# A change to a kernel

A Trainium2 kernel in raw Bass for eight cores. Each change is traced through the code before it is run; then its result is given, and at the end why.

## The inputs

From the reference program:

~~~python
kernel_name = 'mk_seq_postln_d1_jaxref_1024_2b0b7f'
~~~

The reference program's inputs, by name, type and shape, before any split over the cores:

~~~text
L0_attn_x: float32 [4, 4096, 1024]
L0_attn_W_in: float32 [1024, 3072]
L0_attn_b_in: float32 [3072]
L0_attn_k0: float32 [1, 1024, 128]
L0_attn_k1: float32 [1, 1024, 128]
L0_attn_gamma: float32 [1024]
L0_attn_beta: float32 [1024]
L0_attn_W_out: float32 [1024, 1024]
L0_attn_b_out: float32 [1024]
L0_ffn_norm1_w: float32 [1024]
L0_ffn_w1: float32 [4096, 1024]
L0_ffn_act_scale: float32 [1]
L0_ffn_act_bias: float32 [1]
L0_ffn_norm2_w: float32 [4096]
L0_ffn_w2: float32 [1024, 4096]
~~~

## The kernel

This version passes the check below. Parts that the changes do not touch are left out, as marked.

~~~python
import numpy as np
import ml_dtypes
import concourse.bass as bass
import concourse.mybir as mybir
from concourse.bass_utils import run_bass_kernel_spmd
F32 = mybir.dt.float32
BF16 = mybir.dt.bfloat16
F16 = mybir.dt.float16
F8 = mybir.dt.float8e4
OP = mybir.AluOpType
ACT = mybir.ActivationFunctionType
AX = mybir.AxisListType.X
BFnp = ml_dtypes.bfloat16
D = 1024
OPROJ = 3072
HID = 4096
KS = 128
TILE = 128
NHALO = 2
NT = 16
NALL = NHALO + NT
NWELEM = float(HID * D)
LEAD = 8
def _host_consts():
    t = np.arange(256)[:, None]
    f = np.arange(128)[None, :]
    turn = t * (f + 0.5)
    def wrap(p):
        p = np.mod(p, 256.0)
        p = np.where(p >= 128.0, p - 256.0, p)
        return np.where(p == -128.0, 0.0, p)
# ... lines 32 to 36 left out
    def __init__(self, nc):
        self.nc = nc
        self.base = (nc.sbuf_base + 31) // 32 * 32
        self.total = nc.sbuf_top - self.base
        self.cur = 0
    def alloc(self, name, shape, dtype):
        per_part = int(np.prod(shape[1:])) * mybir.dt.size(dtype)
        off = (self.cur + 31) // 32 * 32
        self.cur = off + per_part
        assert self.cur <= self.total, \
            f"SBUF arena overflow at {name}: {self.cur} > {self.total}"
        return self.nc.alloc_sbuf_tensor_at(name, shape, dtype,
                                            offset=self.base + off)
def build_nc():
    nc = bass.Bass("TRN2", target_bir_lowering=False)
    def din(name, shape, dtype=F32):
        return nc.dram_tensor(name, shape, dtype, kind="ExternalInput").ap()
# ... lines 54 to 70 left out
    out_d = nc.dram_tensor("out", [NT * TILE, D], F32, kind="ExternalOutput").ap()
    sc_w2 = nc.dram_tensor("sc_w2", [128, 16 * D], F8, kind="Internal").ap()
    sc_nw2 = nc.dram_tensor("sc_nw2", [1, HID], BF16, kind="Internal").ap()
    sc_xp = nc.dram_tensor("sc_xp", [NT * TILE, D], BF16, kind="Internal").ap()
    ar = Arena(nc)
    A = ar.alloc
# ... lines 77 to 80 left out
    hm_s = A("hm_s", [128, NHALO], F32)
    gamma_s = A("gamma_s", [128, 8], F32)
    beta_s = A("beta_s", [128, 8], F32)
    cc = A("cc", [128, 4], F32)
    asab = A("asab", [128, 2], F32)
    wsum = [A(f"wsum{i}", [128, 32], F32) for i in range(2)]
    wq = [A(f"wq{i}", [128, 4], F32) for i in range(2)]
    ln = {p: A("ln" + p, [128, 5 * NALL], F32) for p in "12"}
    stat = A("stat", [128, 8 * NT], F32)
    ch = A("ch", [128, 8 * 2 * NT], F32)
# ... lines 91 to 97 left out
    o_wg = ar.cur
    Wg = [A(f"Wg{g}", [128, 8 * D], BF16) for g in range(3)]
    o_wo = ar.cur
    Wo = A("Wo", [128, 8 * D], BF16)
# ... lines 102 to 146 left out
    ar.cur = o_xr
    xp_t = [None] + [A(f"xp{i}", [128, D], BF16) for i in (1, 2)]
    out_t = [A(f"outb{i}", [128, D], F32) for i in range(2)]
    t1 = A("t1", [128, D], F32)
    xq1 = A("xq1", [128, D], BF16)
    xp_t[0] = A("xp0", [128, D], BF16)
# ... lines 153 to 161 left out
    def xr_b(j):
        return xr_head[j] if j < 3 else xr_own[(j - 3) % 6]
    def v_b(j):
        return v_head[j] if j < 5 else v_own[(j - 5) % 3]
    def xnT_b(j):
        return xnT_head[j] if j < 5 else xnT_own[(j - 5) % 4]
    from contextlib import ExitStack
    ctx = ExitStack()
    ps = [ctx.enter_context(nc.psum_tensor(f"ps{i}", [128, 1024], F32)) for i in range(4)]
    psT = [p.bitcast(BF16) for p in ps]
    def sem(name):
        return ctx.enter_context(nc.semaphore(name))
    def sems(name, n):
        return [sem(f"{name}{i}") for i in range(n)]
    from concourse.hw_specs import get_activation_tables
    sin_set = exp_set = None
    for _i, _funcs in enumerate(get_activation_tables(nc.m.arch).values()):
        fs = set(_funcs)
        if sin_set is None and ACT.Sin in fs:
            sin_set = _i
        if exp_set is None and {ACT.Identity, ACT.Square, ACT.Relu, ACT.Abs, ACT.Sign,
                                ACT.Ln, ACT.Exp}.issubset(fs):
            exp_set = _i
    MAGIC = 12582912.0
# ... lines 186 to 188 left out
    def half(i, h):
        return ps[i][:, h * 512:(h + 1) * 512]
# ... lines 191 to 193 left out
    gb_in, orow_ld = sem("gb_in"), sem("orow_ld")
    beta_set, beta_mm, wg_set = sem("beta_set"), sem("beta_mm"), sems("wg_set", 3)
    wo_in = sem("wo_in")
    stg_in = sems("stg_in", 5)
# ... lines 198 to 221 left out
    xnh_set, xnTh_set = sem("xnh_set"), sem("xnTh_set")
    sin_done, st1_set, st2_set, job_done, w2a_done = (sem(n) for n in (
        "sin_done", "st1_set", "st2_set", "job_done", "w2a_done"))
    sq1_set, rs1_set, relu_set, relu2_set, sq2_set, rs2_set = (sem(n) for n in (
        "sq1_set", "rs1_set", "relu_set", "relu2_set", "sq2_set", "rs2_set"))
    xnT_set, y2T_set, xq1T_set, xq2T_set = (sem(n) for n in (
        "xnT_set", "y2T_set", "xq1T_set", "xq2T_set"))
    st3_set, on_set = sem("st3_set"), sem("on_set")
    ones_set, xn_set, xg_set, xadd_set, xpo_set, h_set = (sem(n) for n in (
        "ones_set", "xn_set", "xg_set", "xadd_set", "xpo_set", "h_set"))
    rounded, w2_rounded = (sem(n) for n in ("rounded", "w2_rounded"))
    NJ = 112
    def job(k):
        return ("sum", 0, k) if k < 32 else ("sum", 1, k - 32) if k < 64 else \
            ("round", 0, k - 64) if k < 96 else ("keep", 1, k - 80)
    def jobs_of(i):
        return (8 * (i - 3), 8 * (i - 2)) if i < 17 else (NJ, NJ)
    def kept(k):
        return kept_out[k % 2], 16 * ((k - 96) // 2 + 1)
    mean_step = {8: 0, 13: 1}
    def w_piece(w, n):
        if w == 0:
            c, dc = divmod(n, 8)
            return (w1_t[dc * 128:(dc + 1) * 128, c * 1024:(c + 1) * 1024],
                    wq1[:, dc * HID + c * 1024:dc * HID + (c + 1) * 1024])
        return (w2_t[n * 128:(n + 1) * 128, :],
                (wq2a, wq2b)[n // 16][:, (n % 16) * D:(n % 16 + 1) * D])
    def has_v(i):
        return LEAD - 1 <= i and i + 1 < NALL
    ring = [("filt", 0), ("filt", 1), ("t1", 0), ("filt", 2), ("filt", 3), ("t1", 1), ("row", 0),
            ("v", 0), ("t1", 2), ("v", 1), ("t1", 3), ("row", 3), ("v", 2), ("t1", 4), ("v", 3),
            ("t1", 5), ("v", 4), ("t1", 6), ("v", 5), ("t1", 7), ("v", 6), ("row", 1), ("v", 7)]
    for i in range(1, NALL):
        ring += [("f1re", i), ("f1im", i), ("x1", i)]
        ring += [("row", 2)] if i == 2 else []
        ring += [("t2", i - 2)] if i >= 4 else []
        ring += [("v", i + 1)] if has_v(i) else []
        ring += [("i1", i)]
        ring += [("f2re", i - 1), ("f2im", i - 1)] if i >= 3 else []
        ring += [("o", i - 2)] if i >= 4 else []
        ring += [("x2", i - 1)] if i >= 3 else []
        ring += [("mean", mean_step[i])] if i in mean_step else []
        ring += [("t1", i + 2)] if LEAD <= i + 2 < NALL else []
        ring += [("i2", i - 1)] if i >= 3 else []
    ring += [("f2re", 17), ("f2im", 17), ("t3", 0), ("x2", 17), ("t2", 16), ("up", 0), ("i2", 17),
             ("o", 16), ("up", 1), ("t2", 17), ("up", 2), ("t3", 1), ("up", 3), ("o", 17)]
    slot = {use: n % 4 for n, use in enumerate(ring)}
    ring_tail = {slot[use]: use for use in ring[-4:]}
    row_nth = {0: 1, 3: 2, 1: 3, 2: 4}
    def read_out(kind, j):
        return {
            "row": (row_set, row_nth.get(j, 0)), "filt": (k_set, j + 1), "v": (v_raw, j + 1),
            "x1": (x1_set, j), "x2": (x2_set, j - 1),
            "f1re": (re1_set, j), "f1im": (P1_set, 4 * j),
            "f2re": (re2_set, j - 1), "f2im": (P2_set, 4 * j - 4),
            "i1": (y1_set, j), "i2": (y2_set, j - 1), "o": (r_set, j - 1),
            "mean": (scale_set, 3 * j + 1), "up": (relu_set, j + 1),
            "t1": xnT_ready(j), "t2": (y2T_set, j - 1), "t3": (xq1T_set, j + 1),
        }[kind]
    def up_slot(t, c):
        return slot["up", c] if t == 0 else c % 2
    def down_slot(t):
        return 2 if t < NT - 1 else 0
    turns = []
    for _t in range(1, NT):
        turns += [(_t - 1, 0), (_t - 1, 1), (_t - 1, 2), (_t - 1, 3)]
        turns += [(_t + 1, None)] if _t + 1 < NT else []
    turns += [(NT - 1, c) for c in range(4)]
    def turn_half(t, c):
        return psT[3][:, D * (turns.index((t, c)) % 2):D * (turns.index((t, c)) % 2) + D]
    def xn_ready(j):
        return (xnh_set, j + 1) if j < LEAD else (xn_set, j - LEAD + 1)
    def xnT_ready(j):
        return (xnTh_set, j + 1) if j < LEAD else (xnT_set, j - LEAD + 1)
    def xr_landed(j):
        return (xr_in[6 + j], 16) if j < 3 else (xr_in[(j - 3) % 6], 16 * ((j - 3) // 6 + 1))
    def xp_landed(t):
        return xp_in[t % 3], 16 * (t // 3 + 1)
    def lncol(pre, j, k):
        return ln[pre][:, 5 * j + k:5 * j + k + 1]
    def col(buf, n, t, i):
        return buf[:, n * t + i:n * t + i + 1]
    def xsrc(j):
        return x_halo[j * TILE:(j + 1) * TILE, :] if j < NHALO else \
            x_own[(j - NHALO) * TILE:(j - NHALO + 1) * TILE, :]
    def tensor_program(e):
        def pair(kind, j):
            n = ring.index((kind, j))
            if n >= 4:
                e.wait_ge(*read_out(*ring[n - 4]))
            return slot[kind, j]
        def row_beta(g):
            i = pair("row", g)
            if g == 0:
                e.wait_ge(beta_set, 1)
            else:
                e.wait_ge(win_in[g], 128)
            for c in range(8):
                if g == 0:
                    e.wait_ge(wv_in[c], 16)
                for h in range(2):
                    mm = e.matmul(half(i, h), beta_b[:, c * 128:(c + 1) * 128],
                                  Wg[g][:, c * D + h * 512:c * D + (h + 1) * 512],
                                  start=(c == 0), stop=False)
                mm.then_inc(beta_mm, 1)
        def row_bias(g):
            if g == 3:
                i = pair("row", g)
                e.wait_ge(orow_ld, 16)
            else:
                i = slot["row", g]
            if g == 0:
                e.wait_ge(ones_set, 2)
                e.wait_ge(row_ld, 16)
            for h in range(2):
                src = row_in[:, g * D + h * 512:g * D + (h + 1) * 512] if g < 3 else \
                    orow_in[:, h * 512:(h + 1) * 512]
                mm = e.matmul(half(i, h), ones_row[:], src, start=(g == 3), stop=True)
            mm.then_inc(row_mm, 1)
        def filters(k):
            e.wait_ge(kT_in[k], 16)
            e.wait_ge(sin_done, 1)
            for n in range(2):
                i = pair("filt", 2 * k + n)
                for h in range(2):
                    mm = e.matmul(half(i, h), sine[:, n * 128:(n + 1) * 128],
                                  kT[k][:, h * 512:(h + 1) * 512], start=True, stop=True)
                mm.then_inc(filt_mm, 1)
        def project(kind, j, g, done):
            i = pair(kind, j)
            for h in range(2):
                for c in range(8):
                    mm = e.matmul(half(i, h), xnT_b(j)[:, c * 128:(c + 1) * 128],
                                  Wg[g][:, c * D + h * 512:c * D + (h + 1) * 512],
                                  start=(c == 0), stop=(c == 7))
            mm.then_inc(done, 1)
        def turn(half_ps, src, done):
            for c in range(8):
                mm = e.transpose(half_ps[:, c * 128:(c + 1) * 128],
                                 src[:, c * 128:(c + 1) * 128], ident[:])
            mm.then_inc(done, 1)
        def turn_xn(j):
            i = pair("t1", j)
            if j == 0:
                e.wait_ge(ident_in, 16)
            e.wait_ge(*xn_ready(j))
            turn(psT[i][:, 0:D], xn[j % 2], xn_turn)
        def turn_y2(j):
            i = pair("t2", j)
            e.wait_ge(y2_set, j - 1)
            turn(psT[i][:, 0:D], y2, y2_turn)
        def turn_free(t, c):
            n = turns.index((t, c))
            if n < 2:
                e.wait_ge(*read_out(*ring_tail[3]))
            else:
                pt, pc = turns[n - 2]
                e.wait_ge(*((xq1T_set, pt + 1) if pc is None else (xq2T_set, 4 * pt + pc + 1)))
        def turn_xq1(t):
            if t < 2:
                half_ps = psT[pair("t3", t)][:, 0:D]
            else:
                half_ps = turn_half(t, None)
                turn_free(t, None)
            e.wait_ge(xq1_set, t + 1)
            turn(half_ps, xq1, xq1_turn)
        def turn_xq2(t, c):
            turn_free(t, c)
            e.wait_ge(xq2_set, 4 * t + c + 1)
            turn(turn_half(t, c), xq2o[c], xq2_turn)
        def proj_v(j):
            if j == 0:
                e.wait_ge(wg_set[0], 8)
            e.wait_ge(*xnT_ready(j))
            project("v", j, 0, v_mm)
        def proj_x1(j):
            if j == 1:
                e.wait_ge(wg_set[1], 8)
            project("x1", j, 1, x1_mm)
        def proj_x2(j):
            if j == NHALO:
                e.wait_ge(wg_set[2], 8)
            project("x2", j, 2, x2_mm)
        def transform(re, im, j, prev, cur, done):
            for kind, a, b in ((re, "f1a", "f1b"), (im, "f2a", "f2b")):
                i = pair(kind, j)
                for h in range(2):
                    s = slice(h * 512, (h + 1) * 512)
                    e.matmul(half(i, h), wf[a], prev[:, s], start=True, stop=False)
                    mm = e.matmul(half(i, h), wf[b], cur[:, s], start=False, stop=True)
                mm.then_inc(done, 1)
        def forward1(j):
            if j == 1:
                e.wait_ge(trig_set, 2)
                e.wait_ge(v_set, 2)
            else:
                e.wait_ge(v_raw, j + 1)
            transform("f1re", "f1im", j, v_b(j - 1), v_b(j), f1_mm)
        def forward2(j):
            e.wait_ge(y1_set, j)
            transform("f2re", "f2im", j, y1[(j - 1) % 3], y1[j % 3], f2_mm)
        def inverse(kind, j, ready, n, done):
            i = pair(kind, j)
            for k, w in enumerate(("i1", "i2")):
                e.wait_ge(ready, n + k + 1)
                for h in range(2):
                    s = slice(h * 512, (h + 1) * 512)
                    mm = e.matmul(half(i, h), wf[w], Pb[k][:, s], start=(k == 0),
                                  stop=(k == 1), skip_group_check=True)
            mm.then_inc(done, 1)
        def project_out(j):
            i = pair("o", j)
            if j == NHALO:
                e.wait_ge(wo_in, 128)
            e.wait_ge(y2T_set, j - 1)
            for h in range(2):
                for c in range(8):
                    mm = e.matmul(half(i, h), y2T[:, c * 128:(c + 1) * 128],
                                  Wo[:, c * D + h * 512:c * D + (h + 1) * 512],
                                  start=(c == 0), stop=(c == 7))
            mm.then_inc(o_mm, 1)
        def mean(w):
            i = pair("mean", w)
            e.wait_ge(tot_set, w + 1)
            e.matmul(ps[i][:, 0:1], ones_sq[:], wq[w][:, 0:1], start=True,
                     stop=True).then_inc(mean_mm, 1)
# ... lines 448 to 460 left out
                    o = dc * HID + c * 1024 + h * 512
                    mm = e.matmul(half(i, h), xq1T[t % 2][:, dc * 128:(dc + 1) * 128],
                                  wq1[:, o:o + 512], start=(dc == 0), stop=(dc == 7))
            mm.then_inc(up_mm, 1)
        def down(t, c):
            i = down_slot(t)
            if c == 0:
                if t == 0:
                    e.wait_ge(*read_out(*ring_tail[2]))
                elif t < NT - 1:
                    e.wait_ge(add_set, t)
                else:
                    e.wait_ge(relu_set, 4 * t + 3)
            if t == 0 and c < 2:
                e.wait_ge(w2a_done, 8 * (c + 1))
            elif t == 0 and c == 2:
                e.wait_ge(wq2b_in, 32)
            e.wait_ge(xq2T_set, 4 * t + c + 1)
            for h in range(2):
                for q in range(8):
                    n = c * 8 + q
                    o = (n % 16) * D + h * 512
                    mm = e.matmul(half(i, h), xq2T[c][:, q * 128:(q + 1) * 128],
                                  (wq2a, wq2b)[n // 16][:, o:o + 512],
                                  start=(c == 0 and q == 0), stop=(c == 3 and q == 7),
                                  skip_group_check=True)
            mm.then_inc(down_mm, 1)
        filters(0)
        turn_xn(0)
        filters(1)
        turn_xn(1)
        row_beta(0)
        proj_v(0)
        turn_xn(2)
        row_bias(0)
        proj_v(1)
        turn_xn(3)
        row_bias(3)
        proj_v(2)
        turn_xn(4)
        proj_v(3)
        turn_xn(5)
        proj_v(4)
        turn_xn(6)
        proj_v(5)
        turn_xn(7)
        proj_v(6)
        row_beta(1)
        row_bias(1)
        proj_v(7)
        for i in range(1, NALL):
            forward1(i)
            proj_x1(i)
            if i == 2:
                row_beta(2)
                row_bias(2)
            if i >= 4:
                turn_y2(i - 2)
            if has_v(i):
                proj_v(i + 1)
            inverse("i1", i, G1_set, 2 * (i - 1), i1_mm)
            if i >= 3:
                forward2(i - 1)
            if i >= 4:
# ... lines 525 to 527 left out
            if i in mean_step:
                mean(mean_step[i])
            if LEAD <= i + 2 < NALL:
                turn_xn(i + 2)
            if i >= 3:
# ... lines 533 to 572 left out
    def vector_program(e):
        for i, val in enumerate((1e-5, 1e-8, -MAGIC)):
            e.memset(cc[:, i:i + 1], val).then_inc(cc_set, 1)
        def row(g):
            dst, scale = (brow[g], 1.0) if g < 3 else (bo, 0.5)
            e.tensor_scalar(dst[:], ps[slot["row", g]][:], scale, None, OP.mult)._wait_ge(
                row_mm, row_nth[g]).then_inc(row_set, 1)
        def beta_cols():
            e.tensor_scalar(beta_b[:].rearrange("p (c r) -> p c r", c=8),
                            beta_s[:].unsqueeze(2).to_broadcast([128, 8, 128]), 1.0, None,
                            OP.mult)._wait_ge(gb_in, 32).then_inc(beta_set, 1)
        def scale_wv():
            for c in range(8):
                w = Wg[0][:, c * D:(c + 1) * D]
                e.tensor_scalar(w, w, gamma_s[:, c:c + 1], None, OP.mult)._wait_ge(
                    beta_mm, c + 1).then_inc(wg_set[0], 1)
        def tables():
            e.tensor_scalar(trig[:, 0:512], sine[:, 0:512], 1.0, None, OP.mult)._wait_ge(
                sin_done, 1).then_inc(trig_set, 1)
            e.tensor_scalar(trig[:, 512:768], sine[:, 512:768], 1.0 / 128.0, None,
                            OP.mult).then_inc(trig_set, 1)
        def filters(k):
            for n in range(2):
                e.tensor_scalar(Ktab[k][n][:], ps[slot["filt", 2 * k + n]][:], 1.0, None,
                                OP.mult)._wait_ge(filt_mm, 2 * k + n + 1).then_inc(k_set, 1)
        def normalise(j):
            if j >= 2:
                e.wait_ge(xn_turn, j - 1)
            e.tensor_scalar(xn[j % 2][:], xr_b(j)[:], lncol("1", j, 3), lncol("1", j, 4), OP.mult,
                            OP.add)._wait_ge(st1_set, 5 * (j + 1)).then_inc(xnh_set, 1)
        def take_xnT(j):
            e.tensor_scalar(xnT_b(j)[:], psT[slot["t1", j]][:, 0:D], 1.0, None, OP.mult)._wait_ge(
                xn_turn, j + 1).then_inc(xnTh_set, 1)
        def eval_v(j):
            if j >= LEAD:
                e.wait_ge(f1_mm, 2 * (j - 2))
            if j == 0:
                e.wait_ge(row_set, 1)
                e.wait_ge(small_in, 48)
            e.tensor_tensor(v_b(j)[:], ps[slot["v", j]][:], brow[0][:], OP.add)._wait_ge(
                v_mm, j + 1).then_inc(v_raw, 1)
            if j < NHALO:
                e.tensor_scalar(v_b(j)[:], v_b(j)[:], hm_s[:, j:j + 1], None, OP.mult)._wait_ge(
                    v_raw, j + 1).then_inc(v_set, 1)
        def eval_x1(j):
            if j >= 2:
                e.wait_ge(y1_set, j - 1)
            if j == 1:
                e.wait_ge(row_set, 3)
            e.tensor_tensor(x1_b[:], ps[slot["x1", j]][:], brow[1][:], OP.add)._wait_ge(
                x1_mm, j).then_inc(x1_set, 1)
        def eval_x2(j):
            if j >= 3:
                e.wait_ge(y2_set, j - 2)
            else:
                e.wait_ge(row_set, 4)
            e.tensor_tensor(x2_b[:], ps[slot["x2", j]][:], brow[2][:], OP.add)._wait_ge(
                x2_mm, j - 1).then_inc(x2_set, 1)
        def take_y2T(j):
            if j > NHALO:
                e.wait_ge(o_mm, j - 2)
            e.tensor_scalar(y2T[:], psT[slot["t2", j]][:, 0:D], 1.0, None, OP.mult)._wait_ge(
                y2_turn, j - 1).then_inc(y2T_set, 1)
        def products(k, j):
            n, mm, done = ((j, f1_mm, P1_set), (j - 1, f2_mm, P2_set))[k]
            copied, summed = ((re1_set, G1_set), (re2_set, G2_set))[k]
            C, I = Ktab[k]
# ... lines 640 to 648 left out
        def products1(j):
            if j == 1:
                e.wait_ge(k_set, 4)
            elif j < 4:
                e.wait_ge(i1_mm, j - 1)
            else:
                e.wait_ge(i2_mm, j - 3)
            products(0, j)
        def products2(j):
            if j < 17:
                e.wait_ge(i1_mm, j + 1)
            else:
                e.wait_ge(i2_mm, 15)
            products(1, j)
        def gate1(j):
            if j >= 4:
                e.wait_ge(f2_mm, 2 * (j - 3))
            e.wait_ge(x1_set, j)
            e.tensor_tensor(y1[j % 3][:], ps[slot["i1", j]][:], x1_b[:], OP.mult)._wait_ge(
                i1_mm, j).then_inc(y1_set, 1)
        def gate2(j):
            if j > NHALO:
                e.wait_ge(y2_turn, j - 2)
            e.wait_ge(x2_set, j - 1)
            e.tensor_tensor(y2[:], ps[slot["i2", j]][:], x2_b[:], OP.mult)._wait_ge(
                i2_mm, j - 1).then_inc(y2_set, 1)
        def residual(j):
            b = xr_b(j)
            e.wait_ge(xadd_set, j - 1)
            e.scalar_tensor_tensor(b[:], b[:], 2.0, ps[slot["o", j]][:], OP.mult,
                                   OP.add)._wait_ge(o_mm, j - 1).then_inc(r_set, 1)
        def mean_a(w):
            e.reduce_sum(wq[w][:, 0:1], wsum[w][:], axis=AX)._wait_ge(
                job_done, 32 * (w + 1)).then_inc(tot_set, 1)
        def mean_b(w):
            i = slot["mean", w]
            e.tensor_scalar(wq[w][:, 2:3], ps[i][:, 0:1], 1.0 / NWELEM, 1e-5, OP.mult,
                            OP.max)._wait_ge(mean_mm, w + 1).then_inc(scale_set, 1)
            e.reciprocal(wq[w][:, 1:2], wq[w][:, 2:3])._wait_ge(
                scale_set, 3 * w + 1).then_inc(scale_set, 1)
            e.tensor_scalar(wq[w][:, 3:4], wq[w][:, 2:3], -1.0, None,
                            OP.mult).then_inc(scale_set, 1)
        n16 = [0]
        chain_n = [0]
        def round_to(dst, src, m_col, ready, k, qs, ds):
            q = q16[n16[0] % 2]
            n16[0] += 1
            e.tensor_scalar(q[:], src, m_col, 1536.0, OP.mult, OP.add)._wait_ge(
                ready, k).then_inc(qs[0], 1)
            e.tensor_scalar(dst[:], q[:], -1536.0, None, OP.add)._wait_ge(*qs).then_inc(ds, 1)
        def scale_chain(t, pre, amax, w, rs_set, m_set):
            rs, c, ic, m, kk = (col(ch, 8, 2 * t + pre, i) for i in range(1, 6))
            n = chain_n[0]
            chain_n[0] += 3
            e.tensor_scalar(c, amax, rs, 1e-5, OP.mult, OP.max)._wait_ge(
                rs_set, 2 * t + 2).then_inc(chain_set, 1)
            e.reciprocal(ic, c)._wait_ge(chain_set, n + 1).then_inc(chain_set, 1)
            e.tensor_scalar(m, ic, rs, 127.0, OP.mult, OP.mult)._wait_ge(
                chain_set, n + 2).then_inc(chain_set, 1)
            e.tensor_scalar(kk, c, wq[w][:, 2:3], 1.0 / 127.0, OP.mult, OP.mult).then_inc(m_set, 1)
        def quant1(t):
            am = col(stat, 8, t, 1)
            if t == 0:
                e.wait_ge(nw1_in, 16)
                e.wait_ge(xpo_set, 12)
            e.tensor_tensor(t1[:], xp_t[t % 3][:], nw1r[:], OP.mult)._wait_ge(
                *xp_landed(t)).then_inc(t1_set, 1)
            e.reduce_max(am, t1[:], axis=AX, apply_absolute_value=True)._wait_ge(
                t1_set, t + 1).then_inc(am1_set, 1)
            e.wait_ge(am1_set, t + 1)
            scale_chain(t, 0, am, 0, rs1_set, m1_set)
            if t >= 1:
                e.wait_ge(xq1_turn, t)
            round_to(xq1, t1[:], col(ch, 8, 2 * t, 4), chain_set, chain_n[0],
                     (q1_set, t + 1), xq1_set)
        def eval_up(t, c):
            u = 4 * t + c
            if u == 0:
                e.wait_ge(nw2_in, 16)
            e.tensor_tensor(t2f[c][:], t2f[c][:], nw2r[:, c * 1024:(c + 1) * 1024],
                            OP.mult)._wait_ge(sq2_set, u + 1).then_inc(t2_set, 1)
            e.reduce_max(col(am2, 4, t, c), t2f[c][:], axis=AX, apply_absolute_value=True)._wait_ge(
                t2_set, u + 1).then_inc(am2_set, 1)
        def quant2(t):
            ss, am = col(stat, 8, t, 2), col(stat, 8, t, 3)
            e.reduce_sum(ss, ss2[:, 4 * t:4 * t + 4], axis=AX)._wait_ge(
                sq2_set, 4 * t + 4).then_inc(acc_set, 1)
            e.reduce_max(am, am2[:, 4 * t:4 * t + 4], axis=AX)._wait_ge(
                am2_set, 4 * t + 4).then_inc(acc_set, 1)
            e.wait_ge(acc_set, 2 * t + 2)
            scale_chain(t, 1, am, 1, rs2_set, m2_set)
        m_ready = [0]
        def round2(t, c):
            u = 4 * t + c
            if c == 0:
                m_ready[0] = chain_n[0]
            if t >= 1:
                e.wait_ge(xq2_turn, u - 3)
            round_to(xq2o[c], t2f[c][:], col(ch, 8, 2 * t + 1, 4), chain_set, m_ready[0],
                     (q2_set, u + 1), xq2_set)
        def add_stats(t):
            i, o = down_slot(t), out_t[t % 2]
            if t >= 2:
                e.wait_ge(out_done[t % 2], 16 * (t // 2))
            else:
                e.wait_ge(xpo_set, 15 + t)
            e.wait_ge(m2_set, t + 1)
            e.scalar_tensor_tensor(o[:], ps[i][:], col(ch, 8, 2 * t + 1, 5), xp_t[t % 3][:],
                                   OP.mult, OP.add)._wait_ge(down_mm, 4 * t + 4).then_inc(
                add_set, 1)
            bs = bnst[:, 12 * (t % 2):12 * (t % 2) + 12]
            e.wait_ge(add_set, t + 1)
            for h in range(2):
                e.bn_stats(bs[:, h * 6:(h + 1) * 6],
                           o[:, h * 512:(h + 1) * 512]).then_inc(bn_set, 1)
            e.bn_aggr(mv3[:, 8 * t:8 * t + 2], bs)._wait_ge(bn_set, 2 * t + 2).then_inc(mv_set, 1)
            e.tensor_scalar(col(mv3, 8, t, 2), col(mv3, 8, t, 0), -1.0, None, OP.mult)._wait_ge(
                mv_set, 2 * t + 1).then_inc(mv_set, 1)
        normalise(0)
        filters(0)
        take_xnT(0)
        normalise(1)
        beta_cols()
        filters(1)
        take_xnT(1)
        normalise(2)
        scale_wv()
        take_xnT(2)
        normalise(3)
        row(0)
        eval_v(0)
        tables()
        take_xnT(3)
        row(3)
        eval_v(1)
        normalise(4)
        take_xnT(4)
        eval_v(2)
        normalise(5)
        take_xnT(5)
        eval_v(3)
        normalise(6)
        take_xnT(6)
        eval_v(4)
        normalise(7)
        take_xnT(7)
        eval_v(5)
        eval_v(6)
        row(1)
        eval_v(7)
        for i in range(1, NALL):
            products1(i)
            eval_x1(i)
            if i == 2:
                row(2)
            if i >= 4:
                take_y2T(i - 2)
            if has_v(i):
                eval_v(i + 1)
            gate1(i)
            if i >= 3:
                products2(i - 1)
            if i == 17:
                quant1(0)
            if i >= 4:
                residual(i - 2)
# ... lines 815 to 827 left out
        take_y2T(17)
        quant1(1)
        eval_up(0, 0)
        eval_up(0, 1)
# ... lines 832 to 834 left out
        for s in range(1, NT + 2):
# ... lines 836 to 847 left out
            if t + 1 < NT:
                quant1(t + 1)
            if t < NT:
                eval_up(t, 2)
                eval_up(t, 3)
    def scalar_program(e):
        def table(sid):
            e.add_instruction(mybir.InstLoadActFuncSet(
                name=nc.get_next_instruction_name(), act_func_set_id=sid, ins=[], outs=[]))
        def ln_stats(pre, j, n, src, done):
            nmu, sq, lnv, rs, nmr = (lncol(pre, j, k) for k in range(5))
            e.activation(lnj[:], src[:], ACT.Identity, scale=-1.0 / D, accum_out=nmu,
                         saturate=False).then_inc(done, 1)
            e.activation(lnj[:], src[:], ACT.Square, bias=nmu, accum_out=sq,
                         saturate=False)._wait_ge(done, 5 * n + 1).then_inc(done, 1)
            e.activation(lnv, sq, ACT.Ln, scale=1.0 / D, bias=eps5)._wait_ge(
                done, 5 * n + 2).then_inc(done, 1)
            e.activation(rs, lnv, ACT.Exp, scale=-0.5)._wait_ge(done, 5 * n + 3).then_inc(done, 1)
            e.activation(nmr, nmu, ACT.Identity, scale=rs)._wait_ge(
                done, 5 * n + 4).then_inc(done, 1)
        def ln1(j):
            e.wait_ge(*xr_landed(j))
            ln_stats("1", j, j, xr_b(j), st1_set)
        def ln2(j):
            e.wait_ge(r_set, j - 1)
            ln_stats("2", j, j - 2, xr_b(j), st2_set)
        def take_xnT(j):
            if j >= 9:
                e.wait_ge(x2_mm, j - 5)
            e.activation(xnT_b(j)[:], psT[slot["t1", j]][:, 0:D], ACT.Identity)._wait_ge(
                xn_turn, j + 1).then_inc(xnT_set, 1)
        def scale_w(g):
            for c in range(8):
                w = Wg[g][:, c * D:(c + 1) * D]
                e.activation(w, w, ACT.Identity, scale=gamma_s[:, c:c + 1])._wait_ge(
                    beta_mm, 8 * g + c + 1).then_inc(wg_set[g], 1)
        def copy_re1(j):
            if 2 <= j < 4:
                e.wait_ge(i1_mm, j - 1)
            elif j >= 4:
                e.wait_ge(i2_mm, j - 3)
            e.activation(Pb[0][:], ps[slot["f1re", j]][:], ACT.Identity)._wait_ge(
                f1_mm, 2 * j - 1).then_inc(re1_set, 1)
        def copy_re2(j):
            if j < 17:
                e.wait_ge(i1_mm, j + 1)
            else:
                e.wait_ge(i2_mm, 15)
            e.activation(Pb[0][:], ps[slot["f2re", j]][:], ACT.Identity)._wait_ge(
                f2_mm, 2 * j - 3).then_inc(re2_set, 1)
        def take_xq1T(t):
            if t == 0:
                e.wait_ge(xpo_set, 13)
            if t >= 2:
                e.wait_ge(up_mm, 4 * (t - 1))
            src = psT[slot["t3", t]][:, 0:D] if t < 2 else turn_half(t, None)
            e.activation(xq1T[t % 2][:], src, ACT.Identity)._wait_ge(
                xq1_turn, t + 1).then_inc(xq1T_set, 1)
        def take_xq2T(t, c):
            if t >= 1:
                e.wait_ge(down_mm, 4 * (t - 1) + c + 1)
            e.activation(xq2T[c][:], turn_half(t, c), ACT.Identity)._wait_ge(
                xq2_turn, 4 * t + c + 1).then_inc(xq2T_set, 1)
        def work(first, end):
            for k in range(first, end):
                kind, w, n = job(k)
                b = stg[k % 5]
                if kind == "sum":
                    e.activation(b[:], b[:], ACT.Abs, accum_out=wsum[w][:, n:n + 1])._wait_ge(
                        stg_in[k % 5], 16 * (k // 5 + 1)).then_inc(job_done, 1)
                else:
                    if kind == "round" and n == 0:
                        e.wait_ge(x2_mm, 4)
                        e.wait_ge(xpo_set, 1)
                    if k >= 98:
                        e.wait_ge(*kept(k - 2))
                    dst = w_piece(w, n)[1] if kind == "round" else kept_w[k % 2][:]
                    e.activation(dst, b[:], ACT.Sign, bias=nmagic,
                                 saturate=False)._wait_ge(rounded, k - 63).then_inc(job_done, 1)
        def w2_sign(n):
            if n == 0:
                e.wait_ge(v_mm, NALL)
            e.activation(w_piece(1, n)[1], stg[(NJ + n) % 5][:], ACT.Sign, bias=nmagic,
                         saturate=False)._wait_ge(w2_rounded, n + 1).then_inc(w2a_done, 1)
        def quant1(t):
            lnv, rs = (col(ch, 8, 2 * t, i) for i in (0, 1))
            if t == 0:
                e.wait_ge(x1_set, 17)
            else:
                e.wait_ge(sq1_set, t)
            e.activation(xpsq[:], xp_t[t % 3][:], ACT.Square, accum_out=col(stat, 8, t, 0))._wait_ge(
                *xp_landed(t)).then_inc(sq1_set, 1)
            e.activation(lnv, col(stat, 8, t, 0), ACT.Ln, scale=1.0 / D, bias=eps8)._wait_ge(
                sq1_set, t + 1).then_inc(rs1_set, 1)
            e.activation(rs, lnv, ACT.Exp, scale=-0.5)._wait_ge(
                rs1_set, 2 * t + 1).then_inc(rs1_set, 1)
        def relu(t, c):
            u = 4 * t + c
            if c == 0:
                e.wait_ge(m1_set, t + 1)
            if u == 0:
                e.wait_ge(P1_set, 68)
            if u == 1:
                e.wait_ge(P2_set, 64)
            if u >= 2:
                e.wait_ge(h_set, u - 1)
            e.activation(r1s[c % 2][:], ps[up_slot(t, c)][:], ACT.Relu,
                         scale=col(ch, 8, 2 * t, 5))._wait_ge(up_mm, u + 1).then_inc(relu_set, 1)
        def square(t, c):
            u = 4 * t + c
            r = r1s[c % 2]
            e.activation(r[:], r[:], ACT.Square)._wait_ge(relu_set, u + 1).then_inc(relu2_set, 1)
        def power(t, c):
            u = 4 * t + c
            e.wait_ge(*((sq2_set, u) if u else (f1_mm, 34)))
            e.activation(sqj[:], t2f[c][:], ACT.Square, accum_out=col(ss2, 4, t, c))._wait_ge(
                h_set, u + 1).then_inc(sq2_set, 1)
        def quant2(t):
            lnv, rs = (col(ch, 8, 2 * t + 1, i) for i in (0, 1))
            e.activation(lnv, col(stat, 8, t, 2), ACT.Ln, scale=1.0 / HID, bias=eps8)._wait_ge(
                acc_set, 2 * t + 1).then_inc(rs2_set, 1)
            e.activation(rs, lnv, ACT.Exp, scale=-0.5)._wait_ge(
                rs2_set, 2 * t + 1).then_inc(rs2_set, 1)
        def norm(t):
            var, nmu, lnv, rs, nmr = (col(mv3, 8, t, i) for i in range(1, 6))
            o = out_t[t % 2]
            e.activation(lnv, var, ACT.Ln, bias=eps5)._wait_ge(mv_set, 2 * t + 1).then_inc(
                st3_set, 1)
            e.activation(rs, lnv, ACT.Exp, scale=-0.5)._wait_ge(st3_set, 3 * t + 1).then_inc(
                st3_set, 1)
            e.wait_ge(mv_set, 2 * t + 2)
            e.activation(nmr, nmu, ACT.Identity, scale=rs)._wait_ge(st3_set, 3 * t + 2).then_inc(
                st3_set, 1)
            e.activation(o[:], o[:], ACT.Identity, bias=nmr, scale=rs)._wait_ge(
                st3_set, 3 * t + 3).then_inc(on_set, 1)
        e.dma_start(out=ident[:], in_=phase_d[:, 768:896]).then_inc(ident_in, 16)
        e.dma_start(out=gamma_s[:], in_=gamma_t).then_inc(gb_in, 16)
        e.dma_start(out=beta_s[:], in_=beta_t).then_inc(gb_in, 16)
        e.dma_start(out=hm_s[:], in_=hm).then_inc(small_in, 16)
        e.dma_start(out=asab[:, 0:1], in_=as_i[0, :].partition_broadcast(128)).then_inc(small_in, 16)
        e.dma_start(out=asab[:, 1:2], in_=ab_i[0, :].partition_broadcast(128)).then_inc(small_in, 16)
        table(sin_set)
        e.activation(sine[:], phase[:], ACT.Sin, scale=float(np.float32(2.0 * np.pi / 256.0)))._wait_ge(
            phase_in, 16).then_inc(sin_done, 1)
        table(exp_set)
        e.wait_ge(cc_set, 3)
        for j in range(LEAD):
            ln1(j)
        scale_w(1)
        copy_re1(1)
        copy_re1(2)
        scale_w(2)
        for i in range(3, NALL):
            first, end = jobs_of(i)
            copy_re1(i)
            if i >= 5:
                ln2(i - 3)
            if i == 17:
                quant1(0)
            mid = (first + end) // 2
            work(first, mid)
            copy_re2(i - 1)
            if i == 17:
                for n in range(3):
                    w2_sign(n)
            if LEAD <= i + 2 < NALL:
                ln1(i + 2)
            work(mid, end)
            if LEAD <= i + 2 < NALL:
                take_xnT(i + 2)
        copy_re2(17)
        take_xq1T(0)
        ln2(15)
        for n in range(3, 6):
            w2_sign(n)
        ln2(16)
        quant1(1)
        w2_sign(6)
        w2_sign(7)
        relu(0, 0)
        square(0, 0)
        w2_sign(8)
        power(0, 0)
        relu(0, 1)
        square(0, 1)
        w2_sign(9)
        w2_sign(10)
        power(0, 1)
        take_xq1T(1)
        relu(0, 2)
        square(0, 2)
        w2_sign(11)
        w2_sign(12)
        power(0, 2)
        ln2(17)
        relu(0, 3)
        square(0, 3)
        w2_sign(13)
        power(0, 3)
        w2_sign(14)
        w2_sign(15)
        for t in range(1, NT):
            quant2(t - 1)
            relu(t, 0)
            square(t, 0)
            relu(t, 1)
            power(t, 0)
            square(t, 1)
            take_xq2T(t - 1, 0)
            take_xq2T(t - 1, 1)
            power(t, 1)
            relu(t, 2)
            square(t, 2)
            if t >= 2:
                norm(t - 2)
            power(t, 2)
            take_xq2T(t - 1, 2)
            if t + 1 < NT:
                quant1(t + 1)
            relu(t, 3)
            square(t, 3)
            take_xq2T(t - 1, 3)
            if t + 1 < NT:
                take_xq1T(t + 1)
            power(t, 3)
        quant2(NT - 1)
        take_xq2T(NT - 1, 0)
        take_xq2T(NT - 1, 1)
        norm(NT - 2)
        take_xq2T(NT - 1, 2)
        take_xq2T(NT - 1, 3)
        norm(NT - 1)
    def gpsimd_program(e):
        for g in range(3):
            for c in range(8):
                e.dma_start(out=Wg[g][:, c * D:(c + 1) * D],
                            in_=W_in[c * 128:(c + 1) * 128, g * D:(g + 1) * D]).then_inc(
                    wv_in[c] if g == 0 else win_in[g], 16)
            if g == 0:
                e.dma_start(out=row_in[:], in_=b_in).then_inc(row_ld, 16)
                e.dma_start(out=orow_in[:], in_=b_out).then_inc(orow_ld, 16)
                e.memset(ones_row[:], 1.0).then_inc(ones_set, 1)
                e.memset(ones_sq[:], 1.0).then_inc(ones_set, 1)
        def normalise1(j):
            e.wait_ge(xn_turn, j - 1)
            e.tensor_scalar(xn[j % 2][:], xr_b(j)[:], lncol("1", j, 3), lncol("1", j, 4), OP.mult,
                            OP.add)._wait_ge(st1_set, 5 * (j + 1)).then_inc(xn_set, 1)
        def normalise2(j):
            if j > NHALO:
                e.wait_ge(xpo_out, 16 * (j - 2))
            e.tensor_scalar(xpo[:], xr_b(j)[:], lncol("2", j, 3), lncol("2", j, 4), OP.mult,
                            OP.add)._wait_ge(st2_set, 5 * (j - 1)).then_inc(xpo_set, 1)
        def xadd(j):
            if j == NHALO:
                e.wait_ge(row_set, 2)
            b = xr_b(j)
            e.tensor_tensor(b[:], b[:], bo[:], OP.add)._wait_ge(*xn_ready(j)).then_inc(xadd_set, 1)
        def work(first, end):
            for k in range(first, end):
                kind, w, n = job(k)
                b = stg[k % 5]
                if kind != "sum":
                    if n in (0, 16):
                        e.wait_ge(scale_set, 3 * w + 3)
                    e.tensor_scalar(b[:], b[:], wq[w][:, 1:2], MAGIC, OP.mult, OP.add)._wait_ge(
                        stg_in[k % 5], 16 * (k // 5 + 1)).then_inc(rounded, 1)
        def affine(t, c):
            u = 4 * t + c
            if t >= 1:
                e.wait_ge(q2_set, u - 3)
            else:
                e.wait_ge(x2_mm, 16)
            e.tensor_scalar(t2f[c][:], r1s[c % 2][:], asab[:, 0:1], asab[:, 1:2], OP.mult,
                            OP.add)._wait_ge(relu2_set, u + 1).then_inc(h_set, 1)
        def w2_round(n):
            k = NJ + n
            b = stg[k % 5]
            if n == 0:
                e.wait_ge(scale_set, 6)
            e.wait_ge(stg_in[k % 5], 16 * (k // 5 + 1))
            e.tensor_scalar(b[:], b[:], wq[1][:, 1:2], MAGIC, OP.mult, OP.add).then_inc(
                w2_rounded, 1)
        e.dma_start(out=sc_nw2, in_=nw2_r).then_inc(nw2_kept, 16)
        e.wait_ge(filt_mm, 4)
        e.wait_ge(trig_set, 2)
        for c in range(8):
            e.dma_start(out=Wo[:, c * D:(c + 1) * D],
                        in_=W_out[c * 128:(c + 1) * 128, :]).then_inc(wo_in, 16)
        xadd(NHALO)
        for i in range(3, NALL):
            first, end = jobs_of(i)
            mid = (first + end) // 2
            if i == 17:
                e.wait_ge(v_raw, NALL)
                e.dma_start(out=nw1r[:], in_=nw1_r[0, :].partition_broadcast(128)).then_inc(nw1_in, 16)
                for n in range(5):
                    w2_round(n)
            work(first, mid)
            if i >= 5:
                normalise2(i - 3)
            work(mid, end)
            xadd(i)
            if LEAD <= i + 2 < NALL:
                normalise1(i + 2)
        w2_round(5)
        normalise2(15)
        w2_round(6)
        w2_round(7)
        normalise2(16)
        w2_round(8)
        affine(0, 0)
        w2_round(9)
        w2_round(10)
        affine(0, 1)
        w2_round(11)
        w2_round(12)
        affine(0, 2)
        normalise2(17)
        w2_round(13)
        affine(0, 3)
        w2_round(14)
        w2_round(15)
        for t in range(1, NT):
            for c in range(4):
                affine(t, c)
    def sync_program(e):
        def xload(j):
            if j >= 9:
                e.wait_ge(xpo_set, j - 7)
            e.dma_start(out=xr_b(j)[:], in_=xsrc(j)).then_inc(xr_landed(j)[0], 16)
        def xp_store(j):
            e.wait_ge(xpo_set, j - 1)
            e.dma_start(out=sc_xp[(j - NHALO) * TILE:(j - NHALO + 1) * TILE, :],
                        in_=xpo[:]).then_inc(xpo_out, 16)
        def kT_load(k):
            e.dma_start(out=kT[k][:], in_=kT_d[k]).then_inc(kT_in[k], 16)
        def xp_load(t):
            if t == 0:
                e.wait_ge(xpo_set, 12)
            elif t < 3:
                e.wait_ge(xpo_set, 14)
            else:
                e.wait_ge(add_set, t - 2)
            e.wait_ge(xpo_out, 16 * min(t + 1, NT))
            e.dma_start(out=xp_t[t % 3][:],
                        in_=sc_xp[t * TILE:(t + 1) * TILE, :]).then_inc(xp_in[t % 3], 16)
        def load(k):
            w, n = job(k)[1:] if k < NJ else (1, k - NJ)
            e.dma_start(out=stg[k % 5][:], in_=w_piece(w, n)[0]).then_inc(stg_in[k % 5], 16)
        def work(first, end):
            for k in range(first, end):
                e.wait_ge(job_done, k + 1)
                if k >= 96:
                    e.dma_start(out=sc_w2[:, (k - 96) * D:(k - 95) * D],
                                in_=kept_w[k % 2][:]).then_inc(kept_out[k % 2], 16)
                load(k + 5)
        def wq2b_load(h):
            if h == 0:
                e.wait_ge(x1_mm, NALL - 1)
                e.wait_ge(*kept(NJ - 2))
                e.wait_ge(*kept(NJ - 1))
            e.dma_start(out=wq2b[:, 8 * h * D:8 * (h + 1) * D],
                        in_=sc_w2[:, 8 * h * D:8 * (h + 1) * D]).then_inc(wq2b_in, 16)
        def w2_next(first, end):
            for n in range(first, end):
                e.wait_ge(w2a_done, n + 1)
                load(NJ + n + 5)
        def store(t):
            e.wait_ge(on_set, t + 1)
            e.dma_start(out=out_d[t * TILE:(t + 1) * TILE, :], in_=out_t[t % 2][:]).then_inc(
                out_done[t % 2], 16)
# ... lines 1219 to 1224 left out
        for c in range(8):
            e.wait_ge(wv_in[c], 16)
        for j in range(3, 9):
            xload(j)
        e.wait_ge(filt_mm, 4)
        load(0)
        load(1)
        e.wait_ge(row_mm, 4)
        for k in range(2, 5):
            load(k)
        for i in range(3, NALL):
            first, end = jobs_of(i)
            mid = (first + end) // 2
            work(first, mid)
            if 9 <= i + 3 < NALL:
                xload(i + 3)
            if i >= 5:
                xp_store(i - 3)
            if i == 16:
                xp_load(0)
            work(mid, end)
        e.wait_ge(f1_mm, 34)
        e.wait_ge(nw2_kept, 16)
        e.dma_start(out=nw2r[:], in_=sc_nw2[0, :].partition_broadcast(128)).then_inc(nw2_in, 16)
        w2_next(0, 3)
        xp_load(1)
        w2_next(3, 6)
        xp_store(15)
        w2_next(6, 9)
        xp_store(16)
        w2_next(9, 11)
        wq2b_load(0)
        wq2b_load(1)
        xp_store(17)
        for t in range(1, NT):
            if t + 1 < NT:
                xp_load(t + 1)
            if t >= 2:
                store(t - 2)
        store(NT - 2)
        store(NT - 1)
        e.wait_ge(out_done[0], 16 * NT // 2)
        e.wait_ge(out_done[1], 16 * NT // 2)
    with nc.Block() as block:
        @block.sync
        def _(e):
            sync_program(e)
        @block.tensor
        def _(e):
            tensor_program(e)
        @block.vector
        def _(e):
            vector_program(e)
        @block.scalar
        def _(e):
            scalar_program(e)
        @block.gpsimd
        def _(e):
            gpsimd_program(e)
    ctx.close()
    return nc
def kernel(L0_attn_x, L0_attn_W_in, L0_attn_b_in, L0_attn_k0, L0_attn_k1,
           L0_attn_gamma, L0_attn_beta, L0_attn_W_out, L0_attn_b_out,
           L0_ffn_norm1_w, L0_ffn_w1, L0_ffn_act_scale, L0_ffn_act_bias,
           L0_ffn_norm2_w, L0_ffn_w2):
    x = np.ascontiguousarray(np.asarray(L0_attn_x, dtype=np.float32))
    B, T, _ = x.shape
# ... lines 1292 to 1336 left out
~~~

## The check

Each version is built for the chip and then run in the instruction-level simulator with its race detector on. The run must end, and the outputs must be finite and agree with the reference within bounds. A version can fail by a data race, a semaphore race, a deadlock, NaN or inf, wrong values, a read of memory that it has not written, or a refusal by the build. The simulator fills memory that was never written with NaN and refuses most reads of bytes that still belong to an earlier tile.

## Change 1, to the kernel above

~~~diff
--- before.py
+++ after.py
@@ -248,7 +248,7 @@
                 (wq2a, wq2b)[n // 16][:, (n % 16) * D:(n % 16 + 1) * D])
     def has_v(i):
         return LEAD - 1 <= i and i + 1 < NALL
-    ring = [("filt", 0), ("filt", 1), ("t1", 0), ("filt", 2), ("filt", 3), ("t1", 1), ("row", 0),
+    ring = [("filt", 0), ("filt", 1), ("t1", 0), ("t1", 1), ("row", 0), ("filt", 2), ("filt", 3),
             ("v", 0), ("t1", 2), ("v", 1), ("t1", 3), ("row", 3), ("v", 2), ("t1", 4), ("v", 3),
             ("t1", 5), ("v", 4), ("t1", 6), ("v", 5), ("t1", 7), ("v", 6), ("row", 1), ("v", 7)]
     for i in range(1, NALL):
@@ -487,12 +487,12 @@
             mm.then_inc(down_mm, 1)
         filters(0)
         turn_xn(0)
-        filters(1)
         turn_xn(1)
         row_beta(0)
+        filters(1)
         proj_v(0)
+        row_bias(0)
         turn_xn(2)
-        row_bias(0)
         proj_v(1)
         turn_xn(3)
         row_bias(3)
@@ -769,15 +769,15 @@
         take_xnT(0)
         normalise(1)
         beta_cols()
+        take_xnT(1)
+        scale_wv()
+        tables()
+        normalise(2)
         filters(1)
-        take_xnT(1)
-        normalise(2)
-        scale_wv()
+        row(0)
         take_xnT(2)
         normalise(3)
-        row(0)
         eval_v(0)
-        tables()
         take_xnT(3)
         row(3)
         eval_v(1)
@@ -876,11 +876,11 @@
                 e.wait_ge(x2_mm, j - 5)
             e.activation(xnT_b(j)[:], psT[slot["t1", j]][:, 0:D], ACT.Identity)._wait_ge(
                 xn_turn, j + 1).then_inc(xnT_set, 1)
-        def scale_w(g):
+        def scale_w1():
             for c in range(8):
-                w = Wg[g][:, c * D:(c + 1) * D]
+                w = Wg[1][:, c * D:(c + 1) * D]
                 e.activation(w, w, ACT.Identity, scale=gamma_s[:, c:c + 1])._wait_ge(
-                    beta_mm, 8 * g + c + 1).then_inc(wg_set[g], 1)
+                    beta_mm, c + 9).then_inc(wg_set[1], 1)
         def copy_re1(j):
             if 2 <= j < 4:
                 e.wait_ge(i1_mm, j - 1)
@@ -993,26 +993,27 @@
         e.wait_ge(cc_set, 3)
         for j in range(LEAD):
             ln1(j)
-        scale_w(1)
+        scale_w1()
         copy_re1(1)
         copy_re1(2)
-        scale_w(2)
         for i in range(3, NALL):
             first, end = jobs_of(i)
+            a, b, c = (min(first + m, end) for m in (2, 5, 6))
             copy_re1(i)
-            if i >= 5:
-                ln2(i - 3)
+            work(first, a)
+            if LEAD <= i + 2 < NALL:
+                ln1(i + 2)
             if i == 17:
                 quant1(0)
-            mid = (first + end) // 2
-            work(first, mid)
+            work(a, b)
             copy_re2(i - 1)
             if i == 17:
                 for n in range(3):
                     w2_sign(n)
-            if LEAD <= i + 2 < NALL:
-                ln1(i + 2)
-            work(mid, end)
+            work(b, c)
+            if i >= 5:
+                ln2(i - 3)
+            work(c, end)
             if LEAD <= i + 2 < NALL:
                 take_xnT(i + 2)
         copy_re2(17)
@@ -1020,32 +1021,31 @@
         ln2(15)
         for n in range(3, 6):
             w2_sign(n)
-        ln2(16)
-        quant1(1)
-        w2_sign(6)
-        w2_sign(7)
         relu(0, 0)
         square(0, 0)
-        w2_sign(8)
+        w2_sign(6)
+        quant1(1)
         power(0, 0)
+        w2_sign(7)
         relu(0, 1)
         square(0, 1)
+        w2_sign(8)
+        power(0, 1)
+        take_xq1T(1)
         w2_sign(9)
         w2_sign(10)
-        power(0, 1)
-        take_xq1T(1)
         relu(0, 2)
         square(0, 2)
         w2_sign(11)
+        power(0, 2)
         w2_sign(12)
-        power(0, 2)
-        ln2(17)
         relu(0, 3)
         square(0, 3)
         w2_sign(13)
         power(0, 3)
         w2_sign(14)
         w2_sign(15)
+        ln2(16)
         for t in range(1, NT):
             quant2(t - 1)
             relu(t, 0)
@@ -1056,6 +1056,8 @@
             take_xq2T(t - 1, 0)
             take_xq2T(t - 1, 1)
             power(t, 1)
+            if t == 1:
+                ln2(17)
             relu(t, 2)
             square(t, 2)
             if t >= 2:
@@ -1134,6 +1136,10 @@
             e.dma_start(out=Wo[:, c * D:(c + 1) * D],
                         in_=W_out[c * 128:(c + 1) * 128, :]).then_inc(wo_in, 16)
         xadd(NHALO)
+        for c in range(8):
+            w = Wg[2][:, c * D:(c + 1) * D]
+            e.tensor_scalar(w, w, gamma_s[:, c:c + 1], None, OP.mult)._wait_ge(
+                beta_mm, c + 17).then_inc(wg_set[2], 1)
         for i in range(3, NALL):
             first, end = jobs_of(i)
             mid = (first + end) // 2
@@ -1143,33 +1149,33 @@
                 for n in range(5):
                     w2_round(n)
             work(first, mid)
+            if LEAD <= i + 2 < NALL:
+                normalise1(i + 2)
+            work(mid, end)
+            xadd(i)
             if i >= 5:
                 normalise2(i - 3)
-            work(mid, end)
-            xadd(i)
-            if LEAD <= i + 2 < NALL:
-                normalise1(i + 2)
         w2_round(5)
         normalise2(15)
         w2_round(6)
+        affine(0, 0)
         w2_round(7)
-        normalise2(16)
         w2_round(8)
-        affine(0, 0)
-        w2_round(9)
-        w2_round(10)
         affine(0, 1)
-        w2_round(11)
+        for n in range(9, 12):
+            w2_round(n)
+        affine(0, 2)
         w2_round(12)
-        affine(0, 2)
-        normalise2(17)
         w2_round(13)
         affine(0, 3)
         w2_round(14)
         w2_round(15)
+        normalise2(16)
         for t in range(1, NT):
             for c in range(4):
                 affine(t, c)
+                if (t, c) == (1, 1):
+                    normalise2(17)
     def sync_program(e):
         def xload(j):
             if j >= 9:
@@ -1251,14 +1257,15 @@
         w2_next(3, 6)
         xp_store(15)
         w2_next(6, 9)
-        xp_store(16)
         w2_next(9, 11)
         wq2b_load(0)
         wq2b_load(1)
-        xp_store(17)
+        xp_store(16)
         for t in range(1, NT):
             if t + 1 < NT:
                 xp_load(t + 1)
+            if t == 1:
+                xp_store(17)
             if t >= 2:
                 store(t - 2)
         store(NT - 2)
~~~

### Trace

1. Hunks, in the diff's order.
 - `ring` head: the uses at indexes 3 to 6 change order, which moves slots (PSUM pairs `ps0..ps3`).
 - Tensor head: `filters(1)` moves after `row_beta(0)`, and `row_bias(0)` before `turn_xn(2)`.
 - Vector head: `take_xnT(1)`, `scale_wv`, `tables` and `normalise(2)` come before `filters(1)`.
 - `scale_w(g)` becomes `scale_w1`, with wait `c + 9`.
 - Scalar loop: cuts at 2, 5 and 6 jobs; `ln1` earlier, `ln2` later.
 - Scalar tail: `relu(0,0)` before `quant1(1)`; `ln2(16)` after `w2_sign(15)`; `ln2(17)` inside t=1.
 - GpSimd: the scaling of `Wg[2]` is added; `normalise1` earlier, `normalise2` later; tail reordered.
 - Sync: `xp_store(16)` after `wq2b_load`, `xp_store(17)` after `xp_load(2)`.

2. Ring head. The new slots are filt0=0, filt1=1, t1_0=2, t1_1=3, row0=0, filt2=1, filt3=2, v0=3, t1_2=0, v1=1. From index 7 nothing moves. Does each reuse wait for its reader? row0 (n=4) waits `k_set` 1; filt2 waits `k_set` 2; filt3 waits `xnTh_set` 1; v0 waits `xnTh_set` 2; t1_2 waits `row_set` 1; v1 waits `k_set` 3; t1_3 waits `k_set` 4. Each matches the previous holder of its slot, and the tensor calls follow the ring's order, so the wait in `pair` covers each slot.

3. Is there a cycle in the head? Vector runs `normalise(1)`, `beta_cols`, `take_xnT(1)` (xn_turn 2), then `scale_wv`, which needs beta_mm 1..8. Tensor's `row_beta(0)` needs `beta_set` 1 and `k_set` 1, both earlier on Vector. Vector `filters(1)` needs filt_mm 3 and 4, whose matmuls need `xnTh_set` 1, already given. `row(0)` needs row_mm 1: `row_bias(0)` follows `proj_v(0)`, which needs `wg_set[0]` 8 and v0's slot, both given. `take_xnT(2)` needs xn_turn 3, and `turn_xn(2)` needs `row_set` 1, just given. No cycle. row0's open accumulation sits in ps0 while ps1, ps2 and ps3 are written, so no `first_mm` meets its banks. By the Trainium skill's PSUM page, that clearing covers only the bank being written.

4. `tables()` now runs before filt_mm 4. It reads `sine` after `sin_done` and writes `trig`; the `Wo` load still waits both `filt_mm` 4 and `trig_set` 2. Where `trig` lies is among the left-out lines, so nothing follows from that.

5. Weight scaling. `row_beta(0)`, `(1)` and `(2)` give beta_mm 1..8, 9..16 and 17..24. `c + 9` equals the old 8·1+c+1, and `c + 17` is right for g=2. Who orders `gamma_s` and `Wg[2]` for GpSimd? Tensor waited `beta_set` (behind gb_in 32) and `win_in[2]` 128 before those matmuls, so beta_mm carries both. All operands are in SBUF, legal for GpSimd. `proj_x2(2)` waits `wg_set[2]` 8, now met by GpSimd alone.

6. Can GpSimd block there for ever? It waits beta_mm 17, from tensor's loop i=2. That path needs `wg_set[1]` (Scalar), `G1_set` and `v_set` (Vector), and no later GpSimd work. `xadd(2)` lies before it and needs `row_set` 2 and `xnh_set` 3. The wait is reachable.

7. Main loop, question: Sync stops at `xp_store(i-3)` until `normalise2(i-3)`, now the last item of GpSimd's loop i. With first=8(i-3), Sync's `work(first, mid)` has issued loads up to first+8 by then. GpSimd's jobs end at first+7, so its `work(mid, end)` needs no later load. `normalise2(i-3)` needs `ln2(i-3)`, which Scalar reaches after six jobs, first+0..5; their loads are issued too.

8. The kept pieces sharpen it. At i=15, first=96: a=98, b=101, c=102. Scalar job 100 waits `kept(98)` and job 101 waits `kept(99)`; Sync handled 96..99 before its stop. `ln2(12)` follows job 101, so it is reached. Job 102 needs kept(100), stored after the stop opens. i=16 repeats this with 104..109. At i=17 all the cuts are 112 and no job runs. The six-job cut holds.

9. `ln1(i+2)` after two jobs: its data came from `xload(i+2)` in Sync's loop i-1, waiting xpo_set i-5, hence `normalise2(i-4)` at the end of GpSimd's loop i-1. That needs `ln2(i-4)`, given in Scalar's loop i-1. For i=7: `xload(9)` waits xpo_set 2, from `normalise2(3)` in loop 6, after `ln2(3)` in loop 6. `normalise1(i+2)` waits xn_turn i+1, made by tensor's loop i-1. From i = 8, `xadd(i)` writes a row that `normalise1(i)` finished two loops earlier. Nothing points forward.

10. Are the reused rows safe? `xload` still waits `xpo_set, j - 7`; `normalise2` still waits `xpo_out, 16 * (j - 2)`; `xn` reuse still waits `xn_turn, j - 1`. No wait was removed, only moved with its call. st1_set and st2_set still rise in order of j.

11. i=17. Scalar `quant1(0)` needs x1_set 17 and xp0, loaded in Sync's i=16 behind xpo_set 12, met by `normalise2(13)`. Then signs 0..2 use rounds 0..4, then `ln2(14)`, which lets `normalise2(14)` give xpo_set 13 for `take_xq1T(0)`.

12. Tail, w2 chain. Round n≥5 needs load 112+n, issued after w2a_done n-4. Round 5 needs sign 0; `normalise2(15)` needs `ln2(15)`, before sign 3. That frees Sync's `xp_load(1)` (xpo_set 14). `affine(0,0)` comes after round 6, matching `power(0,0)` after sign 6 and `quant1(1)`. Sign 8 needs round 8, load 120, w2a_done 4. Rounds 9..11 need w2a_done 5..7, and signs 3..6 are done. `affine(0,2)` follows round 11, and `power(0,2)` follows sign 11. Rounds 14 and 15 need loads 126 and 127 (w2a_done 10 and 11) from `w2_next(9, 11)`, now with no store in front.

13. Then `ln2(16)`, `normalise2(16)` (xpo_out 224, from xp_store(15)), and xp_store(16) after both wq2b loads. `xp_load(2)` needs xpo_set 14. At t=1, `affine(1,0)` and `affine(1,1)` need q2_set 1 and 2, from `round2(0, ..)`, which needs `quant2(0)` and no `normalise2(17)`. `power(1,1)` precedes `ln2(17)`, then `normalise2(17)` (xpo_out 240, already stored), then `affine(1,2)`. `down(0,2)` needs `wq2b_in` 32, loaded before both moved stores. `xp_load(3)` waits add_set 1, behind xpo_set 15, which is met. No cycle on these lines.

14. Is residual(17) early enough for `ln2(17)`? Its line is left out, but Vector's order there is unchanged and Scalar's wait now comes later.

15. Output buffers over old rows: `add_stats` keeps `xpo_set, 15 + t`, so a late `normalise2(16)` or `(17)` still precedes the writes of `out_t`. The tail's tile buffers (`xq2o`, `xq2T`) written before `ln2(17)` have left-out places; no printed line puts them over live rows.

16. Weighing: no fault was found. The riskiest access is the reused xr row with `normalise2` late in the loop; `xload`'s wait `xpo_set, j - 7` and the six-job cut close it. The forecast is a pass, with the left-out overlays as the remaining doubt.

Verdict before the run: it passes the check (chance of passing: 86 in 100).

### Result

The version passed the check. It also gave the right result on a Trainium2 chip.

## Why change 1 passed

A near version deadlocked:

~~~text
DeadlockException: Deadlock detected!
simulate(): machine quiescent with 15 timeline(s) still parked — deadlock:
  Core 0: DVE waits for PE, PE waits for DVE.
  Core 0: DVE is stuck at I-5839 (TensorScalarPtr, kernel.py:604): xn_turn (Sem164) is 2 and must be >= 3. PE I-683 (Matmult, kernel.py:360) would add 1, but comes 9 instructions after I-674, where PE is stuck; 15 m
~~~

From that version to this one:

~~~diff
--- before.py
+++ after.py
@@ -492,6 +492,6 @@
         filters(1)
         proj_v(0)
+        row_bias(0)
         turn_xn(2)
-        row_bias(0)
         proj_v(1)
         turn_xn(3)
@@ -775,7 +775,7 @@
         normalise(2)
         filters(1)
+        row(0)
         take_xnT(2)
         normalise(3)
-        row(0)
         eval_v(0)
         take_xnT(3)
~~~

The near version broke in the head, around `row 0`. The new `ring` puts `("row", 0)` at index 4 and `("t1", 2)` at index 8, both in slot 0. So `pair("t1", 2)` makes PE wait for `read_out("row", 0)`, which is `row_set` 1. That count comes from Vector's `row(0)`, which waits `row_mm` 1, and `row_mm` 1 comes from PE's `row_bias(0)`.

`row_bias(0)` must therefore precede `turn_xn(2)` on PE, and `row(0)` must precede `take_xnT(2)` on Vector. Here both do. The rule follows from the code: each engine stops at its first unmet wait.

The near version has both pairs reversed. Its message has DVE stuck with `xn_turn` 2, needing 3, which is `take_xnT(2)`, and PE stuck at I-674, nine before the last transpose, I-683. The slot wait, the `xn_ready` wait and eight transposes fit that span, so I-674 is likely the `row_set` wait; the message does not print it. By the code either reversal alone would also close a cycle (not run).

In the starting kernel the same order stood safely: `row 0` was at index 6, slot 2, and `("t1", 2)` waited for `("filt", 3)`. The next user of slot 2 was `("t1", 3)`, issued after `row_bias(0)`.

The trace in hindsight. The forecast was right. Steps 2 and 3 decided it: "t1_2 waits `row_set` 1" and the two moved calls.

Step 7, "Sync stops at `xp_store(i-3)`": for i = 6 to 14 `xload(i+3)` comes first and waits the same count, `xpo_set` i-4.

Step 9, "made by tensor's loop i-1": `xn_turn` i+1 comes from `turn_xn(i)`, in loop i-2, or in the head for i below 8. The same step's "`xload(i+2)` in Sync's loop i-1" holds from i = 7; for i = 6 the load is `xload(8)`, issued before Sync's loop with no `xpo_set` wait.

Step 11, "signs 0..2 use rounds 0..4": they wait `w2_rounded` 1 to 3, so rounds 0 to 2.

None changes the outcome. Steps 4, 14 and 15 rested partly on left-out lines; the pass settles those doubts for this check, and the chip run gave the right result.

To carry over. When a slot ring is reordered, recompute each use's predecessor four places back, and check that on every engine the predecessor's calls (here `row_bias(0)` and `row(0)`) stand before the calls of the use that waits for it (here `turn_xn(2)` and `take_xnT(2)`).
